# A change to a kernel

A Trainium2 kernel in Tile for eight cores. Each change is traced through the code before it is run; then its result is given, and at the end why.

## The inputs

From the reference program:

~~~python
kernel_name = 'mk_sandwich_d1_jaxref_r4_0dc602'
_drawn_inputs = setup_float32
def setup_float32(seed: int=0):
    np.random.seed(seed)
    _w = jnp.asarray
    def _L0_attn_setup():
        import jax, jax.numpy as jnp
        import numpy as np
        D_MODEL = 256
        NUM_HEADS = 16
        D_K = D_MODEL // NUM_HEADS
        B, S = (4, 512)
        key = jax.random.key(0)
        k1, k2, k3 = jax.random.split(key, 3)
        x = jax.random.normal(k1, (B, S, D_MODEL), dtype=jnp.float32)
        w_qkv = jax.random.normal(k2, (3, NUM_HEADS, D_K, D_MODEL), dtype=jnp.float32) / np.sqrt(D_MODEL)
        w_o = jax.random.normal(k3, (D_MODEL, D_MODEL), dtype=jnp.float32) / np.sqrt(D_MODEL)
        return {'x': x, 'w_qkv': w_qkv, 'w_o': w_o}
    _L0_attn_in = _L0_attn_setup()
    def _L0_ffn_setup():
        import jax, jax.numpy as jnp
        import numpy as np
        D_MODEL, D_FF, RANK = (256, 1024, 64)
        B, S = (4, 1024)
        key = jax.random.key(0)
        ks = jax.random.split(key, 7)
        return {'x': jax.random.normal(ks[0], (B, S, D_MODEL), dtype=jnp.float32), 'U1': jax.random.normal(ks[1], (D_MODEL, RANK), dtype=jnp.float32) * 0.02, 'V1': jax.random.normal(ks[2], (RANK, D_FF), dtype=jnp.float32) * 0.02, 'b1': jnp.zeros((D_FF,), dtype=jnp.float32), 'U2': jax.random.normal(ks[3], (D_FF, RANK), dtype=jnp.float32) * 0.02, 'V2': jax.random.normal(ks[4], (RANK, D_MODEL), dtype=jnp.float32) * 0.02, 'b2': jnp.zeros((D_MODEL,), dtype=jnp.float32)}
    _L0_ffn_in = _L0_ffn_setup()
    _d = {'L0_attn_x': _L0_attn_in['x'], 'L0_attn_w_qkv': _L0_attn_in['w_qkv'], 'L0_attn_w_o': _L0_attn_in['w_o'], 'L0_ffn_U1': _L0_ffn_in['U1'], 'L0_ffn_V1': _L0_ffn_in['V1'], 'L0_ffn_b1': _L0_ffn_in['b1'], 'L0_ffn_U2': _L0_ffn_in['U2'], 'L0_ffn_V2': _L0_ffn_in['V2'], 'L0_ffn_b2': _L0_ffn_in['b2']}
    _x0 = _d['L0_attn_x']
    _d['L0_attn_x'] = jax.random.normal(jax.random.fold_in(jax.random.key(0), 1), (8, 1024, 256), dtype=_x0.dtype)
    del _x0
    return _d
def setup_float32(seed=0):
    import zlib
    import numpy as np
    out = dict(_drawn_inputs(seed))
    spreads = {'L0_ffn_b1': (0.0, 0.1), 'L0_ffn_b2': (0.0, 0.1)}
    factors = {'L0_ffn_U1': 3.59, 'L0_ffn_V1': 3.605}
    for name, (base, spread) in spreads.items():
        noise = np.random.default_rng([zlib.crc32(name.encode()), seed]).standard_normal(out[name].shape)
        drawn = base * np.exp(spread * noise) if base else spread * noise
        out[name] = jnp.asarray(drawn.astype(out[name].dtype))
    for name, factor in factors.items():
        out[name] = (out[name] * factor).astype(out[name].dtype)
    return out
def setup_inputs():
    return {k: jnp.asarray(v).astype(jnp.bfloat16) for k, v in setup_float32(0).items()}
~~~

## The kernel

This version passes the check below.

~~~python
from contextlib import ExitStack
from concourse import mybir
from concourse.libnrt import ArmIdentity
from concourse.kernels.custom_comms.operand import get_peer_info
import concourse.bass as bass
from concourse.masks import make_identity
FP = mybir.dt.float32
BF = mybir.dt.bfloat16
AF = mybir.ActivationFunctionType
ALU = mybir.AluOpType
EPS = 1e-5
NCH = 4
CW = 256
def input_shard_spec():
    return {"L0_attn_x": (("core_a", "core_b", "hbm"), None, None)}
def kernel(tc, ins, outs):
    nc = tc.nc
    out = outs[0]
    x_d = ins["L0_attn_x"][0].rearrange("(c t p) m -> c p t m", c=NCH, p=128)
    wqkv_d = ins["L0_attn_w_qkv"].rearrange("q h k m -> (q h k) m").rearrange("(r p) m -> p r m", p=128)
    with tc.sbuf_pool(name="const", bufs=1) as cp, \
         tc.sbuf_pool(name="work", bufs=2) as wp, \
         tc.sbuf_pool(name="ptp", bufs=8) as ptp, tc.sbuf_pool(name="gsp", bufs=3) as gp_, \
         tc.psum_pool(name="psp", bufs=1) as psp:
        def bank(b, n=1, dt=FP):
            t = psp.tile([128, 512 * n], FP, name=f"bank{b}_{n}", offset=2048 * b)
            return t[:] if dt == FP else t[:].bitcast(dt)
        pair_n = [0]
        def pair():
            pair_n[0] += 1
            return 2 * ((pair_n[0] - 1) % 3)
        def ms(dt=FP):
            return bank(7, 1, dt)
        xs = [cp.tile([128, 2, 256], BF, name=f"x{c}") for c in range(NCH)]
        wq_sb = cp.tile([128, 6, 256], BF, name="wq_sb")
        wo_sb = cp.tile([128, 2, 256], BF, name="wo_sb")
        u1 = cp.tile([128, 2, 64], BF, name="u1")
        v1 = cp.tile([128, 1024], BF, name="v1")
        u2 = cp.tile([128, 8, 64], BF, name="u2")
        v2 = cp.tile([128, 256], BF, name="v2")
        v2c = cp.tile([128, 1, 256], BF, name="v2c")
        nc.sync.dma_start(out=xs[0][:], in_=x_d[0])
        nc.gpsimd.memset(v1[64:128, :], 0.0)
        nc.gpsimd.memset(v2[64:128, :], 0.0)
        nc.scalar.dma_start(out=wq_sb[:], in_=wqkv_d)
        for c in range(1, NCH):
            nc.sync.dma_start(out=xs[c][:], in_=x_d[c])
        nc.sync.dma_start(out=wo_sb[:], in_=ins["L0_attn_w_o"].rearrange("(r p) d -> p r d", p=128))
        nc.sync.dma_start(out=u1[:], in_=ins["L0_ffn_U1"].rearrange("(c p) r -> p c r", p=128))
        nc.sync.dma_start(out=v1[0:64, :], in_=ins["L0_ffn_V1"][:, :])
        nc.sync.dma_start(out=v1[64:65, :], in_=ins["L0_ffn_b1"][:].unsqueeze(0))
        nc.sync.dma_start(out=u2[:], in_=ins["L0_ffn_U2"].rearrange("(c p) r -> p c r", p=128))
        nc.sync.dma_start(out=v2[0:64, :], in_=ins["L0_ffn_V2"][:, :])
        nc.sync.dma_start(out=v2[64:65, :], in_=ins["L0_ffn_b2"][:].unsqueeze(0))
        warm = cp.tile([128, 512], BF, name="warm")
        ident = cp.tile([128, 128], BF, name="ident")
        nhalf = cp.tile([128, 2], FP, name="nhalf")
        par = cp.tile([128, 2], FP, name="par")
        wT = cp.tile([128, 3, 2, 256], BF, name="wT")
        woT = cp.tile([128, 2, 256], BF, name="woT")
        va = cp.tile([128, 8, 16, 17], BF, name="va")
        xT = [cp.tile([128, 2, CW], BF, name=f"xT{c}") for c in range(NCH)]
        qs = [cp.tile([128, 2, CW], BF, name=f"qs{c}") for c in range(NCH)]
        qp2 = [cp.tile([128, 2, 8, CW], BF, name=f"qp{c}") for c in range(2)]
        qp = [qp2[c % 2] for c in range(NCH)]
        kT = [cp.tile([128, 2, CW], BF, name=f"kT{c}") for c in range(NCH)]
        x1 = [cp.tile([128, 2, 256], FP, name=f"x1_{c}") for c in range(NCH)]
        res = [cp.tile([128, 256], BF, name=f"res{i}") for i in range(8)]
        pT1 = [cp.tile([128, CW], BF, name=f"pT1_{c}") for c in range(5)]
        qf = [cp.tile([128, 128], BF, name=f"qf{i}") for i in range(8)]
        every = [cp.tile([128, 8, 256], BF, name=f"ev{i}") for i in range(8)]
        def stats(src, tag, split=False):
            k = len(src)
            st = wp.tile([128, 2, 6], FP, name="st" + tag)
            mv = wp.tile([128, 2, 2], FP, name="mv" + tag)
            rs = wp.tile([128, 2], FP, name="rs" + tag)
            for t in range(k):
                nc.vector.bn_stats(st[:, t, :], src[t])
            def rest():
                for t in range(k):
                    nc.vector.bn_aggr(mv[:, t, :], st[:, t, :])
                ve = wp.tile([128, 2], FP, name="ve" + tag)
                nc.vector.tensor_scalar(ve[:, 0:k], mv[:, 0:k, 1], EPS, None, op0=ALU.add)
                nc.gpsimd.tensor_tensor(rs[:, 0:k], ve[:, 0:k], nhalf[:, 0:k], op=ALU.pow)
                return mv, rs
            return rest if split else rest()
        def ln_T(src, dst, tag, split=False):
            k = len(src)
            if split:
                rest = stats(src, tag, True)
                yield -1
                mv, rs = rest()
            else:
                mv, rs = stats(src, tag)
            yield -2
            xn = wp.tile([128, 2, 256], BF, name="xn" + tag)
            for t in range(k):
                nc.vector.tensor_scalar(xn[:, t, :], src[t], mv[:, t, 0:1], rs[:, t:t + 1],
                                        op0=ALU.subtract, op1=ALU.mult)
            yield 1
            to_T([xn[:, t, :] for t in range(k)], dst)
            yield 2
        def to_T(src, dst):
            k = len(src)
            ps = ms(BF)[:, 0:256 * k].rearrange("p (a q) -> p a q", a=2)
            for mc in range(2):
                for t in range(k):
                    nc.tensor.transpose(ps[:, mc, t * 128:(t + 1) * 128], src[t][:, mc * 128:(mc + 1) * 128], ident[:])
            nc.vector.tensor_copy(dst, ps)
        def wtrans(i):
            ps = bank(pair(), 1, BF)
            for r in range(2):
                for mc in range(2):
                    nc.tensor.transpose(ps[:, mc * 256 + r * 128:mc * 256 + r * 128 + 128],
                                        wq_sb[:, 2 * i + r, mc * 128:(mc + 1) * 128], ident[:])
            dst = wT[:, i, :, :].rearrange("p c d -> p (c d)")
            return lambda: nc.scalar.copy(dst, ps[:, 0:512])
        def pad_op(eng, c, s_, b, T):
            eng.tensor_scalar(qp[c][32 * s_:32 * s_ + 32, T, 2 * s_ + b, :], qs[c][32 * s_:32 * s_ + 32, T, :],
                              par[32 * s_:32 * s_ + 32, b:b + 1], None, op0=ALU.mult)
        def qk_mm(c, qk, T, dst):
            for mc in range(2):
                nc.tensor.matmul(dst, lhsT=wT[:, qk, mc, T * 128:(T + 1) * 128], rhs=xT[c][:, mc, :], start=(mc == 0), stop=(mc == 1))
        def prep0():
            src = [xs[0][:, t, :] for t in range(2)]
            mv, rs = stats(src, "z")
            yield
            xn = wp.tile([128, 2, 256], BF, name="xnz")
            for t in range(2):
                nc.vector.tensor_scalar(xn[:, t, :], src[t], mv[:, t, 0:1], rs[:, t:t + 1], op0=ALU.subtract, op1=ALU.mult)
            yield
            to_T([xn[:, t, :] for t in range(2)], xT[0][:])
            yield
            pb, pk = pair(), pair()
            q0, q1 = bank(pb)[:, 0:256], bank(pb + 1)[:, 0:256]
            k0, k1 = bank(pk)[:, 0:256], bank(pk + 1)[:, 0:256]
            qk_mm(0, 0, 0, q0)
            qk_mm(0, 1, 0, k0)
            qk_mm(0, 0, 1, q1)
            qk_mm(0, 1, 1, k1)
            nc.vector.tensor_copy(qs[0][:, 0, :], q0)
            nc.scalar.copy(kT[0][:, 0, :], k0)
            for j in range(8):
                if j < 6:
                    pad_op(nc.vector, 0, j // 2, j % 2, 0)
                else:
                    nc.scalar.activation(qp[0][96:128, 0, j, :], q0[96:128, :], AF.Copy, scale=par[96:128, j % 2:j % 2 + 1])
            nc.scalar.copy(kT[0][:, 1, :], k1)
            nc.vector.tensor_copy(qs[0][:, 1, :], q1)
            yield
            for j in range(8):
                pad_op(nc.vector, 0, j // 2, j % 2, 1)
                if j == 2:
                    yield
            yield
        def v_gen(c):
            ps = ms().rearrange("p (t d) -> p t d", t=2)
            for t in range(2):
                for mc in range(2):
                    nc.tensor.matmul(ps[:, t, :], lhsT=xT[c][:, mc, t * 128:(t + 1) * 128], rhs=wT[:, 2, mc, :],
                                     start=(mc == 0), stop=(mc == 1))
            nc.vector.tensor_copy(va[:, 2 * c:2 * c + 2, :, 0:16], ps.rearrange("p t (h d) -> p t h d", d=16))
            yield 2
        def prep(c):
            yield from ln_T([xs[c][:, t, :] for t in range(2)], xT[c], "a", c == 1)
            pb = pair()
            ps = [bank(pb + qk).rearrange("p (t q) -> p t q", t=2) for qk in range(2)]
            for T in range(2):
                qk_mm(c, 0, T, ps[0][:, T, :])
            nc.vector.tensor_copy(qs[c][:], ps[0])
            yield 1
            for T in range(2):
                qk_mm(c, 1, T, ps[1][:, T, :])
            nc.vector.tensor_copy(kT[c][:], ps[1])
            yield -1
            while c >= 2 and now[0] + 2 < last_S[2 * c - 3]:
                yield -1
            if c == 1:
                for s_ in range(4):
                    for b in range(2):
                        pad_op(nc.vector, c, s_, b, slice(0, 2))
            else:
                for h in range(8):
                    nc.sync.dma_start(out=qp[c][16 * h:16 * h + 16, :, h, :], in_=qs[c][16 * h:16 * h + 16, :, :])
            yield 1
            yield from v_gen(c)
        def wo_prep():
            ps = ms(BF)[:, 0:512].rearrange("p (a b) -> p a b", a=2)
            for r in range(2):
                for dc in range(2):
                    nc.tensor.transpose(ps[:, dc, r * 128:(r + 1) * 128], wo_sb[:, r, dc * 128:(dc + 1) * 128], ident[:])
            centre(woT, ps, 128, 2)
            yield 2
        def centre(dst, src, p, k):
            st = wp.tile([128, 2, 6], FP, name="stw")
            mv = wp.tile([128, 2, 2], FP, name="mvw")
            for j in range(k):
                nc.vector.bn_stats(st[0:p, j, :], src[:, j, :])
            for j in range(k):
                nc.vector.bn_aggr(mv[0:p, j, :], st[0:p, j, :])
            for j in range(k):
                nc.vector.tensor_scalar(dst[:, j, :], src[:, j, :], mv[0:p, j, 0:1], None, op0=ALU.subtract)
        def v2_prep():
            centre(v2c, v2[:].unsqueeze(1), 128, 1)
            yield 1
        units = [(0, 0, 0), (1, 0, 1), (1, 0, 0), (0, 1, 0), (1, 1, 1), (1, 1, 0)]
        for i in range(2, 8):
            units += [(i, 0, i), (i, 1, i)] + [(i, T, kb) for T in range(2) for kb in range(i)]
        N = len(units)
        a_order = [0, 3, 1, 2, 4, 5] + list(range(6, N))
        first_of, last_of, last_S = {}, {}, {}
        for n in a_order:
            first_of.setdefault(units[n][0], n)
            last_of[units[n][0]] = n
            last_S[units[n][0]] = max(n, last_S.get(units[n][0], 0))
        pieces = [(0, 1), (2, 3), (4, 5), (6,), (7,)]
        piece_of = {i: k for k, p in enumerate(pieces) for i in p}
        st_sc, st_pt, st_av, st_at = {}, {}, {}, {}
        def S(n):
            i, T, kb = units[n]
            sc = bank(pair(), 2).rearrange("p (h q) -> p h q", h=8)
            st_sc[n] = sc
            kk = kT[kb // 2][:, T, (kb % 2) * 128:(kb % 2) * 128 + 128]
            for b in range(2):
                nc.tensor.matmul(sc[:, 4 * b:4 * b + 4, :], lhsT=kk, rhs=qp[i // 2][:, T, 4 * b:4 * b + 4, (i % 2) * 128:(i % 2) * 128 + 128],
                                 start=True, stop=True)
        def E(n):
            i, T, kb = units[n]
            sc = st_sc.pop(n)
            pt = ptp.tile([128, 8, 128], BF, name="pt")
            st_pt[n] = pt
            nc.scalar.activation(pt[:], sc, AF.Exp, scale=0.25)
            if kb == i:
                nc.gpsimd.affine_select(out=pt[:], in_=pt[:], pattern=[[0, 8], [1, 128]],
                                        base=0, channel_multiplier=-1, compare_op=ALU.is_ge, fill=0.0)
        def A(n):
            i, T, kb = units[n]
            pt = st_pt.pop(n)
            first, last = n == first_of[i], n == last_of[i]
            if first:
                st_av[i] = bank(6)[:, 0:272].rearrange("p (h d) -> p h d", d=17)
            av = st_av[i]
            for hh in range(8):
                nc.tensor.matmul(av[:, T * 8 + hh, :], lhsT=pt[:, hh, :], rhs=va[:, kb, T * 8 + hh, :],
                                 start=(first and hh == 0), stop=last, skip_group_check=True)
            if last:
                p = piece_of[i]
                t = pieces[p].index(i)
                if t == 0:
                    st_at[p] = wp.tile([128, 2, 256], BF, name=f"at{p}")
                rc = wp.tile([128, 16], FP, name="rc")
                nc.vector.reciprocal(rc[:], av[:, :, 16])
                nc.vector.tensor_tensor(st_at[p][:, t, :].rearrange("p (h d) -> p h d", d=16), av[:, :, 0:16],
                                        rc[:].unsqueeze(2).to_broadcast([128, 16, 16]), op=ALU.mult)
                if t == len(pieces[p]) - 1:
                    add(post(p), 0 if p == 4 else 2)
        def tok(tile_list, p):
            return [tile_list[i // 2][:, i % 2, :] for i in pieces[p]]
        def post(p):
            k = len(pieces[p])
            W = 128 * k
            at = st_at[p]
            nc.gpsimd.memset(pT1[p][64:128, 0:W], 1.0)
            for i in pieces[p]:
                nc.gpsimd.memset(qf[i][64:128, :], 1.0)
            aT = wp.tile([128, 2, CW], BF, name="aT")
            to_T([at[:, t, :] for t in range(k)], aT[:, :, 0:W])
            yield 2
            ps = ms().rearrange("p (t m) -> p t m", t=2)
            for t in range(k):
                for dc in range(2):
                    nc.tensor.matmul(ps[:, t, :], lhsT=aT[:, dc, t * 128:(t + 1) * 128], rhs=woT[:, dc, :],
                                     start=(dc == 0), stop=(dc == 1))
            mv, rs = stats([ps[:, t, :] for t in range(k)], "b")
            yield ("hold", -2)
            xr, x1r = tok(xs, p), tok(x1, p)
            for t in range(k):
                nc.vector.scalar_tensor_tensor(x1r[t], ps[:, t, :], rs[:, t:t + 1], xr[t], op0=ALU.mult, op1=ALU.add)
            yield -1
            hT = wp.tile([128, 2, CW], BF, name="hT")
            yield from ln_T(x1r, hT[:, :, 0:W], "c")
            pp = ms()[0:64, 0:W]
            for mc in range(2):
                nc.tensor.matmul(pp, lhsT=u1[:, mc, :], rhs=hT[:, mc, 0:W], start=(mc == 0), stop=(mc == 1))
            nc.vector.tensor_copy(pT1[p][0:64, 0:W], pp)
            yield 1
        gst, fst = {}, {}
        def H(i):
            ph = bank(pairH(i), 2)
            p = piece_of[i]
            o = 128 * pieces[p].index(i)
            for f in range(8):
                nc.tensor.matmul(ph[:, f * 128:(f + 1) * 128], lhsT=v1[:, f * 128:(f + 1) * 128], rhs=pT1[p][:, o:o + 128], start=True, stop=True)
            fst[i] = ph
        def G(i):
            gst[i] = gp_.tile([128, 8, 128], BF, name="gs")
            nc.scalar.activation(gst[i][:], fst[i].rearrange("p (f q) -> p f q", f=8), AF.Gelu_apprx_tanh)
        def Q(i):
            pq = bank(6)[0:64, 0:128]
            for f in range(8):
                nc.tensor.matmul(pq, lhsT=u2[:, f, :], rhs=gst[i][:, f, :], start=(f == 0), stop=(f == 7))
            nc.vector.tensor_copy(qf[i][0:64, :], pq)
        def F(i):
            ps = bank(hp[2] + i % 2)[:, 0:256]
            nc.tensor.matmul(ps, lhsT=qf[i][:], rhs=v2c[:, 0, :], start=True, stop=True)
            fst[i] = ps, stats([ps], f"d{i % 2}")[1]
        def O(i):
            ps, rs = fst[i]
            nc.vector.scalar_tensor_tensor(res[i][:], ps, rs[:, 0:1], x1[i // 2][:, i % 2, :], op0=ALU.mult, op1=ALU.add)
            send(i)
        def pairH(i):
            return hp[i % 2]
        bg = []
        now = [0]
        held = []
        def add(gen, d=0, front=False, pe=True):
            e = [now[0] + d, gen, pe]
            bg.insert(0, e) if front else bg.append(e)
            return e
        def advance(e):
            try:
                r = next(e[1])
            except StopIteration:
                if e in bg:
                    bg.remove(e)
                return False
            if isinstance(r, tuple):
                held.append(e)
                r = r[1]
            e[0] = now[0] + abs(r)
            e[2] = r > 0
            return True
        def step(force=False, pe=True):
            for e in held or list(bg):
                if force or e[0] <= now[0] and (pe or not e[2]):
                    if e in held:
                        held.remove(e)
                    if advance(e):
                        return
        def finish(e):
            while held:
                advance(held.pop())
            while advance(e):
                while held:
                    advance(held.pop())
        with ExitStack() as tail, tc.manual_schedule(engines={mybir.EngineType.PE, mybir.EngineType.Activation, mybir.EngineType.DVE, mybir.EngineType.Pool}):
            nc.vector.memset(warm[:], 0.0)
            make_identity(nc, ident[:])
            nc.gpsimd.memset(nhalf[:], -0.5)
            nc.vector.memset(qp[0][:, 0, :, :], 0.0)
            nc.gpsimd.memset(qp[0][:, 1, :, :], 0.0)
            wps = bank(6)
            def heat(k):
                for _ in range(k):
                    nc.tensor.matmul(wps, lhsT=warm[:, 0:128], rhs=warm[:], start=True, stop=True)
            heat(9)
            nc.vector.tensor_reduce(par[:], ident[:].rearrange("p (s b d) -> p b s d", b=2, d=16), op=ALU.add, axis=mybir.AxisListType.XY)
            p0 = prep0()
            next(p0)
            wt = [wtrans(i) for i in range(3)]
            wt[0]()
            wt[1]()
            next(p0)
            pe = {1: add(prep(1), 0, False, False)}
            step(True)
            next(p0)
            step(True)
            heat(2)
            next(p0)
            wt[2]()
            step(True)
            S(0)
            nc.gpsimd.memset(qp[1][:, 0, :, :], 0.0)
            next(p0)
            step(True)
            next(p0)
            nc.gpsimd.memset(va[:, :, :, 16:17], 1.0)
            nc.gpsimd.memset(qp[1][:, 1, :, :], 0.0)
            S(1)
            step(True)
            nxt = 0
            ready_av = 0
            for n in range(N):
                now[0] = n
                if n + 2 < N:
                    i2 = units[n + 2][0]
                    if n + 2 >= 6 and n + 2 == first_of[i2] and i2 % 2 == 0:
                        finish(pe[i2 // 2])
                    S(n + 2)
                E(n)
                for _ in range(2):
                    if nxt < N:
                        m = a_order[nxt]
                        i, T, kb = units[m]
                        if n < m + (3 if kb == i else 2) or (m == first_of[i] and n < ready_av):
                            break
                        A(m)
                        nxt += 1
                        if m == last_of[i]:
                            ready_av = n + 2
                if n == 3:
                    pe[2] = add(prep(2), 0, True, False)
                if n == 8:
                    add(wo_prep(), 0, True)
                if n == 44:
                    add(v2_prep(), 0, False, False)
                if n == 18:
                    pe[3] = add(prep(3), 0, True, False)
                if n == 0:
                    step(True)
                    step(True)
                    add(v_gen(0), 0, True)
                elif n == 1:
                    step(True)
                elif n >= 4:
                    step(pe=n % 2 == 0 or n >= 42)
            cc = tail.enter_context(tc.collective(replica_groups=[list(range(8))], shared_outs=[e[:] for e in every], sems=8))
            od = out.rearrange("r (i p) m -> i p r m", p=128)
            home = {ArmIdentity(k, n=128).logical: ArmIdentity(k, n=128).pa for k in range(128)}
            def send(i):
                for arm in tc.SwitchCoreId([mybir.EngineType.Pool, mybir.EngineType.SP], n=128):
                    rank = arm.logical % 8
                    base = arm.logical - rank
                    if rank != 0:
                        to = get_peer_info(arm.pa, home[base])
                        cc.remote_dma(every[i][:, rank, :], res[i][:], remote_sem=cc.sems[i], pid=to.peer_pid,
                                      routing_id=to.peer_routing_id, dma_engine_mask=to.peer_dma_mask)
                    else:
                        if i == 0:
                            cc.wait_entry_barrier(synchronizes=[])
                        inc = sum(bin(get_peer_info(home[base + r], arm.pa).peer_dma_mask).count("1") for r in range(1, 8))
                        cc.wait_inc(cc.sems[i], inc, acquire=[every[i][:]])
                        nc.sync.dma_start(out=od[i][:, 1:8, :], in_=every[i][:, 1:8, :])
                        nc.sync.dma_start(out=od[i][:, 0, :], in_=res[i][:])
            while bg:
                step(True)
            hp = [pair(), pair(), pair()]
            def heat2(k):
                ps = bank(hp[2])
                for _ in range(k):
                    nc.tensor.matmul(ps, lhsT=warm[:, 0:128], rhs=warm[:], start=True, stop=True)
            H(0)
            while nxt < N - 1:
                A(a_order[nxt])
                nxt += 1
            H(1)
            A(a_order[nxt])
            heat2(4)
            chain = bg.pop()[1]
            next(chain)
            heat2(2)
            for i in range(7):
                G(i)
                if i in (0, 2, 4, 5, 6):
                    next(chain)
                if i < 1:
                    heat2(2)
                Q(i)
                if i < 5:
                    H(i + 2)
                if i >= 1:
                    O(i - 1)
                F(i)
            for _ in chain:
                pass
            H(7)
            G(7)
            O(6)
            Q(7)
            F(7)
            O(7)
~~~

## The check

Each version is built for the chip and then run in the instruction-level simulator with its race detector on. The run must end, and the outputs must be finite and agree with the reference within bounds. A version can fail by a data race, a semaphore race, a deadlock, NaN or inf, wrong values, a read of memory that it has not written, or a refusal by the build. The simulator fills memory that was never written with NaN and refuses most reads of bytes that still belong to an earlier tile. Tile gives a tile its slot at its first write; tiles of one tag take their slots in the order in which the code first writes them, while other ready work may be reordered; a deadlock over slots is found when the kernel is built.

## Change 1, to the kernel above

~~~diff
--- before.py
+++ after.py
@@ -8,8 +8,11 @@
 BF = mybir.dt.bfloat16
 AF = mybir.ActivationFunctionType
 ALU = mybir.AluOpType
+AX = mybir.AxisListType
 EPS = 1e-5
+SAFE = 4 * 60.0
 NCH = 4
+ENG = [mybir.EngineType.PE, mybir.EngineType.Activation, mybir.EngineType.DVE, mybir.EngineType.Pool]
 CW = 256
 def input_shard_spec():
     return {"L0_attn_x": (("core_a", "core_b", "hbm"), None, None)}
@@ -56,6 +59,9 @@
         ident = cp.tile([128, 128], BF, name="ident")
         nhalf = cp.tile([128, 2], FP, name="nhalf")
         par = cp.tile([128, 2], FP, name="par")
+        ind = cp.tile([128, 8], FP, name="ind")
+        big = cp.tile([128, NCH, 2, 2], FP, name="big")
+        flag = cp.tile([1, 1], mybir.dt.int32, name="flag")
         wT = cp.tile([128, 3, 2, 256], BF, name="wT")
         woT = cp.tile([128, 2, 256], BF, name="woT")
         va = cp.tile([128, 8, 16, 17], BF, name="va")
@@ -67,6 +73,10 @@
         x1 = [cp.tile([128, 2, 256], FP, name=f"x1_{c}") for c in range(NCH)]
         res = [cp.tile([128, 256], BF, name=f"res{i}") for i in range(8)]
         pT1 = [cp.tile([128, CW], BF, name=f"pT1_{c}") for c in range(5)]
+        low = cp.tile([128, 128], FP, name="low")
+        lowT = cp.tile([128, 128], FP, name="lowT")
+        identf = cp.tile([128, 128], FP, name="identf")
+        ones8 = cp.tile([8, 128], FP, name="ones8")
         qf = [cp.tile([128, 128], BF, name=f"qf{i}") for i in range(8)]
         every = [cp.tile([128, 8, 256], BF, name=f"ev{i}") for i in range(8)]
         def stats(src, tag, split=False):
@@ -173,6 +183,7 @@
                 qk_mm(c, 1, T, ps[1][:, T, :])
             nc.vector.tensor_copy(kT[c][:], ps[1])
             yield -1
+            largest(c)
             while c >= 2 and now[0] + 2 < last_S[2 * c - 3]:
                 yield -1
             if c == 1:
@@ -184,6 +195,81 @@
                     nc.sync.dma_start(out=qp[c][16 * h:16 * h + 16, :, h, :], in_=qs[c][16 * h:16 * h + 16, :, :])
             yield 1
             yield from v_gen(c)
+        def largest(c):
+            for j, t in enumerate((qs[c], kT[c])):
+                nc.vector.tensor_reduce(big[:, c, j, :], t[:], op=ALU.max, axis=AX.X, apply_absolute_value=True)
+        def guard():
+            bm = wp.tile([128, 2, 2], FP, name="bm")
+            pr = wp.tile([128, 2], FP, name="pr")
+            nc.vector.tensor_reduce(bm[:], big[:].rearrange("p c j t -> p j t c"), op=ALU.max, axis=AX.X)
+            nc.vector.tensor_tensor(pr[:], bm[:, 0, :], bm[:, 1, :], op=ALU.mult)
+            ps = ms()[0:1, 0:16]
+            for T in range(2):
+                nc.tensor.matmul(ps[:, 8 * T:8 * T + 8], lhsT=pr[:, T:T + 1], rhs=ind[:], start=True, stop=True)
+            tb = wp.tile([1, 1], FP, name="tb")
+            nc.vector.tensor_reduce(tb[:], ps, op=ALU.max, axis=AX.X)
+            nc.vector.tensor_scalar(flag[:], tb[:], SAFE, None, op0=ALU.is_gt)
+            yield 2
+        def exact(i):
+            c, o = i // 2, 128 * (i % 2)
+            if i % 2 == 0:
+                for T in range(2):
+                    nc.vector.tensor_tensor(qp[c][:, T, :, :], qs[c][:, T, :].unsqueeze(1).to_broadcast([128, 8, CW]),
+                                            ind[:].unsqueeze(2).to_broadcast([128, 8, CW]), op=ALU.mult)
+            mx = wp.tile([128, 16], FP, name="mx")
+            for T in range(2):
+                for h in range(8):
+                    sc = bank(pair(), 2)
+                    for kb in range(i + 1):
+                        nc.tensor.matmul(sc[:, kb * 128:kb * 128 + 128], lhsT=qp[c][:, T, h, o:o + 128],
+                                         rhs=kT[kb // 2][:, T, (kb % 2) * 128:(kb % 2) * 128 + 128], start=True, stop=True)
+                    nc.vector.tensor_tensor(sc[:, i * 128:i * 128 + 128], sc[:, i * 128:i * 128 + 128], low[:], op=ALU.add)
+                    nc.vector.tensor_reduce(mx[:, T * 8 + h:T * 8 + h + 1], sc[:, 0:i * 128 + 128], op=ALU.max, axis=AX.X, negate=True)
+            mps = ms()[0:8, 0:256].rearrange("p (t q) -> p t q", t=2)
+            for T in range(2):
+                nc.tensor.transpose(mps[:, T, :], mx[:, 8 * T:8 * T + 8], identf[:])
+            mp = wp.tile([8, 2, 8, 128], FP, name="mp")
+            for T in range(2):
+                nc.vector.tensor_tensor(mp[:, T, :, :], mps[:, T, :].unsqueeze(1).to_broadcast([8, 8, 128]),
+                                        identf[0:8, 0:8].unsqueeze(2).to_broadcast([8, 8, 128]), op=ALU.mult)
+            av = bank(6)[:, 0:272].rearrange("p (h d) -> p h d", d=17)
+            for T in range(2):
+                for kb in range(i + 1):
+                    sc = bank(pair(), 2).rearrange("p (h q) -> p h q", h=8)
+                    for b in range(2):
+                        nc.tensor.matmul(sc[:, 4 * b:4 * b + 4, :], lhsT=kT[kb // 2][:, T, (kb % 2) * 128:(kb % 2) * 128 + 128],
+                                         rhs=qp[c][:, T, 4 * b:4 * b + 4, o:o + 128], start=True, stop=False)
+                        nc.tensor.matmul(sc[:, 4 * b:4 * b + 4, :], lhsT=ones8[:], rhs=mp[:, T, 4 * b:4 * b + 4, :], start=False, stop=True)
+                    pt = ptp.tile([128, 8, 128], BF, name="pt")
+                    if kb == i:
+                        nc.vector.tensor_tensor(sc, sc, lowT[:].unsqueeze(1).to_broadcast([128, 8, 128]), op=ALU.add)
+                    nc.scalar.activation(pt[:], sc, AF.Exp, scale=0.25)
+                    for hh in range(8):
+                        nc.tensor.matmul(av[:, T * 8 + hh, :], lhsT=pt[:, hh, :], rhs=va[:, kb, T * 8 + hh, :],
+                                         start=(T == 0 and kb == 0 and hh == 0), stop=(T == 1 and kb == i), skip_group_check=True)
+            normalise(i, av)
+        def fallback():
+            nc.gpsimd.memset(low[:], 0.0)
+            nc.gpsimd.affine_select(out=lowT[:], in_=low[:], pattern=[[1, 128]], base=0, channel_multiplier=-1,
+                                    compare_op=ALU.is_ge, fill=-1e30)
+            nc.gpsimd.affine_select(out=low[:], in_=low[:], pattern=[[-1, 128]], base=0, channel_multiplier=1,
+                                    compare_op=ALU.is_ge, fill=-1e30)
+            nc.gpsimd.memset(ones8[:], 1.0)
+            make_identity(nc, identf[:])
+            for i in range(8):
+                exact(i)
+            for p in range(4):
+                for _ in post(p):
+                    pass
+            for i in range(2):
+                H(i, fst[i])
+        def normalise(i, av):
+            p = piece_of[i]
+            t = pieces[p].index(i)
+            rc = wp.tile([128, 16], FP, name="rc")
+            nc.vector.reciprocal(rc[:], av[:, :, 16])
+            nc.vector.tensor_tensor(st_at[p][:, t, :].rearrange("p (h d) -> p h d", d=16), av[:, :, 0:16],
+                                    rc[:].unsqueeze(2).to_broadcast([128, 16, 16]), op=ALU.mult)
         def wo_prep():
             ps = ms(BF)[:, 0:512].rearrange("p (a b) -> p a b", a=2)
             for r in range(2):
@@ -247,11 +333,8 @@
                 p = piece_of[i]
                 t = pieces[p].index(i)
                 if t == 0:
-                    st_at[p] = wp.tile([128, 2, 256], BF, name=f"at{p}")
-                rc = wp.tile([128, 16], FP, name="rc")
-                nc.vector.reciprocal(rc[:], av[:, :, 16])
-                nc.vector.tensor_tensor(st_at[p][:, t, :].rearrange("p (h d) -> p h d", d=16), av[:, :, 0:16],
-                                        rc[:].unsqueeze(2).to_broadcast([128, 16, 16]), op=ALU.mult)
+                    st_at[p] = cp.tile([128, 2, 256], BF, name=f"at{p}")
+                normalise(i, av)
                 if t == len(pieces[p]) - 1:
                     add(post(p), 0 if p == 4 else 2)
         def tok(tile_list, p):
@@ -285,8 +368,8 @@
             nc.vector.tensor_copy(pT1[p][0:64, 0:W], pp)
             yield 1
         gst, fst = {}, {}
-        def H(i):
-            ph = bank(pairH(i), 2)
+        def H(i, ph=None):
+            ph = bank(pairH(i), 2) if ph is None else ph
             p = piece_of[i]
             o = 128 * pieces[p].index(i)
             for f in range(8):
@@ -343,7 +426,7 @@
             while advance(e):
                 while held:
                     advance(held.pop())
-        with ExitStack() as tail, tc.manual_schedule(engines={mybir.EngineType.PE, mybir.EngineType.Activation, mybir.EngineType.DVE, mybir.EngineType.Pool}):
+        with ExitStack() as tail, tc.manual_schedule(engines=set(ENG)):
             nc.vector.memset(warm[:], 0.0)
             make_identity(nc, ident[:])
             nc.gpsimd.memset(nhalf[:], -0.5)
@@ -354,7 +437,8 @@
                 for _ in range(k):
                     nc.tensor.matmul(wps, lhsT=warm[:, 0:128], rhs=warm[:], start=True, stop=True)
             heat(9)
-            nc.vector.tensor_reduce(par[:], ident[:].rearrange("p (s b d) -> p b s d", b=2, d=16), op=ALU.add, axis=mybir.AxisListType.XY)
+            nc.vector.tensor_reduce(par[:], ident[:].rearrange("p (s b d) -> p b s d", b=2, d=16), op=ALU.add, axis=AX.XY)
+            nc.vector.tensor_reduce(ind[:], ident[:].rearrange("p (h d) -> p h d", d=16), op=ALU.add, axis=AX.X)
             p0 = prep0()
             next(p0)
             wt = [wtrans(i) for i in range(3)]
@@ -402,6 +486,12 @@
                     pe[2] = add(prep(2), 0, True, False)
                 if n == 8:
                     add(wo_prep(), 0, True)
+                if n == 4:
+                    largest(0)
+                if n == 46:
+                    add(guard(), 0)
+                if n == 54:
+                    unsafe = nc.values_load(flag[:], engines=ENG, min_val=0, max_val=1)
                 if n == 44:
                     add(v2_prep(), 0, False, False)
                 if n == 18:
@@ -447,6 +537,8 @@
             A(a_order[nxt])
             heat2(4)
             chain = bg.pop()[1]
+            with tc.If(unsafe > 0, preferred_fallthrough_block=False):
+                fallback()
             next(chain)
             heat2(2)
             for i in range(7):
~~~

### Trace

1. Hunks in order.
   - Constants `AX`, `SAFE = 240`, `ENG`.
   - New `cp` tiles: `ind`, `big`, `flag`, `low`, `lowT`, `identf`, `ones8`.
   - `prep` gains `largest(c)`.
   - New functions: `largest`, `guard` (bank 7), `exact` (all three PSUM pairs, banks 6 and 7), `fallback`, `normalise`.
   - `at{p}` moves from `wp` to `cp`.
   - `H` takes an optional PSUM view.
   - `ENG` replaces the literal engine set.
   - `ind` is reduced beside `par`.
   - Loop hooks: `largest(0)` at n=4, `guard` at 46, `values_load` at 54.
   - `tc.If(unsafe > 0)` is placed after `chain = bg.pop()[1]`.

2. `ind`. `ident` viewed as `p (h d) -> p h d` with d=16 and summed over X gives `ind[p,h]=1` for p//16==h. It is written right after `par`, before `guard` reads it. Its [128,8] shape fits the `rhs` use. Closed.

3. `big`: are all four chunks written before `guard`? N is 6 plus 6+8+10+12+14+16 = 72. `largest(0)` runs at n=4, after `prep0` filled `qs[0]` and `kT[0]`. Chunk 1 is forced by `finish(pe[1])` at n=4 (first unit of i=2 is 6), chunk 2 at n=18 (first of i=4 is 20), and chunk 3 at n=40 (first of i=6 is 42). `guard` is added at 46. The slices `big[:, c, j, :]` are [128,2], matching the reduce of [128,2,256]. Closed.

4. `flag`: is it written before `values_load` at n=54? `post(2)` is added when `A(41)` runs, at n=43, with due time 45. `v2_prep` is added at 44 and advances there. At 45 `post(2)` does its transposes and is next due at 47. At 46 `v2_prep` ends, and `advance` returns False, so the loop goes on to `guard`, whose whole body precedes its first yield. Even with some slippage there are eight steps before 54. Closed by `elif n >= 4: step(pe=n % 2 == 0 or n >= 42)`.

5. Bank 7 in `guard`: could it cut into another user's tile? `step` serves `held` first, and `post` holds its bank-7 result with `("hold", -2)`. The transposed data of `post(2)` are copied out by `to_T` before its yield. The two matmuls write columns 0-7 and 8-15, each a complete group. DVE reads a single PSUM operand. Closed.

6. Value of the flag. q and k are close to unit normals. A per-feature maximum over 1024 tokens is about 3.4, a product about 11.8, and a 16-term sum about 190 with spread near 7. The maximum over heads and cores lies near 210, below 240. The fallback should not be taken, so its arithmetic decides no value; its instructions and tile allocations are still built.

7. Space. The constants and `every` come to roughly 105 KiB, `ptp` and `gsp` to 22 KiB. In `wp` the largest new tag is `mp`: 2*8*128*4 = 8 KiB, two slots, 16 KiB. The total is near 160 KiB, against about 208 KiB usable by the Trainium skill's SBUF page. Closed.

8. Operand rules in `exact`. `sc + low` and `sc + lowT` each have one PSUM input and one SBUF input, with fp32 output in PSUM. The transposes of `mx` use fp32 `identf` into fp32 `mps`. The product for `mp` has one PSUM input. `ones8` and `mp` are both fp32 with K=8. The Trainium skill's PSUM page allows at most one PSUM tensor input on VectorE; that holds throughout. GpSimd touches only `low`, `lowT`, `ones8`, `identf`. Closed.

9. `at{p}` in `cp`: five names, one slot each, written first by `A` and again by `normalise` in `exact`. `chain` is `post(4)`, not yet started, so its reads come after the branch. Re-running `post(0..3)` rewrites `x1`, `pT1` and `qf` before later consumers. Closed.

10. PSUM pairs around the branch. The order is:
    - `hp = [pair(), pair(), pair()]`, one full turn of the three pairs;
    - `H(0)`: `ph = bank(hp[0], 2)`, kept as `fst[0]`;
    - `H(1)`: the same in `hp[1]`, kept as `fst[1]`;
    - the `If`, then `G(0)` reading `fst[0]`.

    In the original no tile takes those banks before `G(0)` and `G(1)` have read them: `H(2)` comes after `G(0)`, `heat2` and `F` use `hp[2]`, and `Q` uses bank 6.

11. What does `exact(0)` take first? `sc = bank(pair(), 2)`. `pair()` has period three, so this call returns `hp[0]`. `bank` calls `psp.tile(..., name=f"bank{b}_{n}", offset=2048 * b)`: the same name, offset and shape as the tile behind `fst[0]`, in a pool with `bufs=1`. The next head takes `hp[1]`, colliding with `fst[1]`. `exact(0)` through `exact(7)` go round the pairs many times.

12. Is the tile behind `fst[0]` finished by then? No. It is written again by `H(i, fst[i])` at the end of `fallback` and read by `nc.scalar.activation(gst[i][:], fst[i]...)` in `G(0)`, after the `If`. A tile is given back once all of its accessors are done. So the first matmul of `exact(0)` needs a slot whose release depends on instructions placed after it.

13. Can reordering break the wait? PE, Activation, DVE and Pool are all under `tc.manual_schedule`, so their written order stands. `G(0)` is outside the block and after it, and the contents of an `If` are scheduled as a unit. The `H(i, fst[i])` accessor is later in the same block on PE. The matmul cannot receive the slot until `G(0)`, and `G(0)` cannot be placed before the block ends. That is a cycle.

14. Does passing `fst[i]` as `ph` save it? It restores the data for the taken branch and avoids a second allocation, but it also extends the old tile's life across the new tiles on the same bytes. Does the untaken branch save it? No, because slots are assigned when the kernel is built. One uncertainty remains: with an explicit `offset` the pool might only track addresses and let an old tile return; the printed code does not show this.

15. Remaining places. The `If` needs `unsafe` on the engines used inside, and the fallback uses PE, Activation, DVE and Pool only, which is `ENG`. Bank 6 is free at the branch, since `normalise(7, av)` was issued by the last `A`. Bank 7 is free, since `bg` is drained and `chain` has not started. No other conflict appears.

16. Weighing. The guard, the load and the untaken arithmetic close. The one fault is the allocation of `bank{hp[0]}_2` inside `fallback` while `fst[0]` still has a later reader. It arises on every schedule and at build time, as a deadlock over a PSUM slot. The forecast is that the build finds a cycle; the main chance of a pass is explicit offsets being exempt from waiting for release.

Verdict before the run: it deadlocks (chance of passing: 36 in 100).

### Result

The version deadlocked.

~~~text
concourse.bass_interp.DeadlockException: Deadlock detected!
Tile bank4_2_1703 (needed by I-1704, InstMatmult from kernel.py::224) is waiting for a slot of tag 'offset=8192 bytes=4096 bufs=1 align_bytes=32' of pool 'psp' (bufs=1); all of that tag's slots are held by bank4_2_1644.
If the tiles on a line above must be live at the same time, raise bufs= for their tag or give some of them another tag.
If tiles on the same bytes must be live at the same time, give one of them other bytes, for example with offset= or a larger ring window.
Core 0, ins I-1705, InstTensorTensor from kernel.py::226 deadlocked waiting for instruction I-1704, InstMatmult from kernel.py::224 to complete in instruction I-1705
Core 0, ins I-1706, InstTensorReduce from kernel.py::227 deadlocked waiting for instruction I-1705, InstTensorTensor from kernel.py::226 to complete in instruction I-1706
Core 0, ins I-1708, InstMatmult from kernel.py::224 deadlocked waiting for instruction I-1704, InstMatmult from kernel.py::224 to start in instruction I-1708
Core 0, ins I-1709, InstTensorTensor from kernel.py::226 deadlocked waiting for instruction I-1708, InstMatmult from kernel.py::224 to complete in instruction I-1709
Core 0, ins I-1709, InstTensorTensor from kernel.py::226 deadlocked waiting for instruction I-1706, InstTensorReduce from kernel.py::227 to start in instruction I-1709
Core 0, ins I-1710, InstTensorReduce from kernel.py::227 deadlocked waiting for instruction I-1709, InstTensorTensor from kernel.py::226 to complete in instruction I-1710
Core 0, ins I-1712, InstMatmult from kernel.py::224 deadlocked waiting for instruction I-1708, InstMatmult from kernel.py::224 to start in instruction I-1712
Core 0, ins I-1713, InstTensorTensor from kernel.py::226 deadlocked waiting for instruction I-1710, InstTensorReduce from kernel.py::227 to start in instruction I-1713
Core 0, ins I-1714, InstTensorReduce from kernel.py::227 d
~~~

## Trying a fix

Steps 11 to 13 found it: bank4_2_1703, the first `sc` of `exact(0)`, waits for bank4_2_1644, the `fst[0]` of `H(0)` on `hp[0]` = 4, read later by `G(0)`. `hp[1]` holds `fst[1]` alike. Both `sc` allocations in `exact` need the free pair, `hp[2]`.

~~~diff
--- before.py
+++ after.py
@@ -220,5 +220,5 @@
             for T in range(2):
                 for h in range(8):
-                    sc = bank(pair(), 2)
+                    sc = bank(hp[2], 2)
                     for kb in range(i + 1):
                         nc.tensor.matmul(sc[:, kb * 128:kb * 128 + 128], lhsT=qp[c][:, T, h, o:o + 128],
@@ -236,5 +236,5 @@
             for T in range(2):
                 for kb in range(i + 1):
-                    sc = bank(pair(), 2).rearrange("p (h q) -> p h q", h=8)
+                    sc = bank(hp[2], 2).rearrange("p (h q) -> p h q", h=8)
                     for b in range(2):
                         nc.tensor.matmul(sc[:, 4 * b:4 * b + 4, :], lhsT=kT[kb // 2][:, T, (kb % 2) * 128:(kb % 2) * 128 + 128],
~~~

The only tile on `hp[2]` before the branch is that of `heat2(4)`, with no later accessor, and each `sc` is fully consumed before the next is written. `fst[0]` and `fst[1]` keep their bytes and are refilled by `H(i, fst[i])`. Space is unchanged; using one pair in series adds no cycle. The remaining risk is a fault in the branch machinery or the register load that the deadlock hid. Chance of passing: 80 in 100.

The patched version read memory that it had not written, or went out of bounds.

~~~text
concourse.bass_interp.WorkerFailure: Worker process crashed during simulation: 1 (exit code 1), 2 (exit code 1), 3 (exit code 1), 4 (exit code 1), 5 (exit code 1), 6 (exit code 1), 7 (exit code 1), 8 (exit code 1)
Worker 1 raised RuntimeError: Attempt to read data for sbuf tensor flag_140 (id: 23) accessed memory that's uninitialized
(The other workers' errors are in this exception's `raised`, and on stderr.)
~~~

### A second try, on top of the first

The first fault is gone; one it hid shows: `flag` is read unwritten. Step 4 is wrong. `prep(2)`, `wo_prep` and `prep(3)` stand in front, so `post(0)` starts only at n=30 and ends at 42. At 46 the one advance goes to `post(2)`, not past it to `guard`. `post(1)` or `post(2)` takes, or by its hold blocks, every step from 47 to 53, and the step at 54 goes to `v2_prep`, after the `values_load`. `guard` first runs at n=57, so the load precedes the write in every engine's order. The load needs a place where `guard` has surely run: after `while bg: step(True)`, which drains it, and before the `If`. Placing it there depends on no count and leaves the order of `post` alone. `largest` runs for all four chunks by n=40, so `big` has no such slip.

~~~diff
--- before.py
+++ after.py
@@ -491,6 +491,4 @@
                 if n == 46:
                     add(guard(), 0)
-                if n == 54:
-                    unsafe = nc.values_load(flag[:], engines=ENG, min_val=0, max_val=1)
                 if n == 44:
                     add(v2_prep(), 0, False, False)
@@ -525,4 +523,5 @@
             while bg:
                 step(True)
+            unsafe = nc.values_load(flag[:], engines=ENG, min_val=0, max_val=1)
             hp = [pair(), pair(), pair()]
             def heat2(k):
~~~

After the drain `guard` has issued the write of `flag`, so the load on each engine of `ENG` is ordered behind it and reads 0 or 1. `guard` reads only `big` and `ind`, both written long before. The load takes no tile and no PSUM bank, so it opens no new slot cycle. What remains is the branch itself, whose run has not been reached yet, and a flag near 210 against 240, whose other arm should also give right values. Chance of passing: 84 in 100.

The patched version passed the check.

The pass confirms the two mends together; the first was run alone and failed on `flag`, the second was not run alone, and the patched version was not run on a chip. The patch cures both faults. It gives up loading `flag` while the loop runs: `ENG` now loads after the drain, before `H(0)`. The first try's "The only tile on `hp[2]` before the branch" is false: `S` used that pair earlier, and only from `hp` on is it `heat2(4)` alone. The pass does not show that the `If` was ever taken.

## Why change 1 failed

By the message and the tile rules, a byte range with one slot belongs to a tile until its last accessor, even when that accessor stands after an `If` that is not taken. Before the change no block stood there, and `H(2)` reused the first pair only after `G(0)`.

The second rule: a read waits only for writes that the code has already issued, so a write issued later cannot supply it. Counting loop steps does not prove that a generator in `bg` has run; the drain does. The kernel before the change had no such load.

On a chip. The build stops while the instructions are being ordered, so no program exists and nothing reaches a chip.

The trace in hindsight. The forecast of a deadlock was right, and by the real cause; steps 10 to 13 decide it.

Step 4 is false: its eight steps of slack leave out the backlog in `bg`, since `post(0)` had not even started before n=30. Step 16's "The one fault" falls with it, and so does its claim that the load closes. The first message could not show this second fault, because ordering stopped on the PSUM slot; the run after the first try did.

Step 8 is false in "GpSimd touches only `low`, `lowT`, `ones8`, `identf`": `fallback` also runs `post`, whose GpSimd work includes the memsets of `pT1` and `qf` and the `pow` into `rs`.

The doubt in step 14, whether an explicit `offset` escapes the wait, is settled: the message treats the offset as a tag with one slot. Step 6's estimate of 210 stays a guess: a pass does not print the value of `flag`, and the branch is built either way.

To carry over. When a block that allocates PSUM tiles is inserted between a tile's writer and its last reader, work out which banks the rotation hands out inside the block and compare them with every older tile that is still read or written later, inside the block or after it, even if the branch is never taken. Where a value comes from a queued generator, replay the queue step by step, or read the value only after that generator has been run to its end, by `finish` or by draining the queue.
